# A change to a kernel

A Trainium2 kernel in raw Bass. Each change is traced through the code before it is run; then its result is given, and at the end why.

## The inputs

From the reference program:

~~~python
kernel_name = 'mk_cond_resid_d2_seqx_r4_3ade89'
~~~

The reference program's inputs, by name, type and shape:

~~~text
x: float32 [128, 64, 1024]
cond_128: float32 [128, 128]
fside_S_0: float32 [64]
L0_cond_weight: float32 [64, 16, 9]
L0_cond_c_weight: float32 [64, 128]
L1_cond_W0: float32 [128, 128]
L1_cond_b0: float32 [128]
L1_cond_W1: float32 [128, 128]
L1_cond_b1: float32 [128]
L1_cond_W2: float32 [128, 8]
L1_cond_b2: float32 [8]
L1_cond_weight: float32 [8, 64, 64, 1]
L1_cond_bias_k: float32 [8, 64]
~~~

## The kernel

This version passes the check below.

~~~python
from contextlib import ExitStack
import numpy as np
import concourse.bass as bass
from concourse import mybir
F32 = mybir.dt.float32
F32R = mybir.dt.float32r
I32 = mybir.dt.int32
ALU = mybir.AluOpType
ACT = mybir.ActivationFunctionType
AX = mybir.AxisListType
P = 128
NS, C, L = 128, 64, 1024
G, TAPS, PAD = 4, 9, 4
CG = C // G
KQ = 4
PH = 8
NJ = L // PH
JB = NJ // 32
CC = CG // KQ
SG = 2 * G
S = 4
NB = NS // S
PR = S // 2
NP = NS // 2
KE = 8
D = 128
XW = PAD + L
TJ = NJ + 1
BANK = 512
EX = 2 * KE + 1
AO = P // EX
AGG = -(-(C + 1) // AO)
AGG_OUT = [min(AO, C - AO * a) for a in range(AGG)]
MLP_PARTS = {"condt": NS, "w0": D, "w1": D, "w2": KE, "b0": 1, "b1": 1, "fside": 1,
             "smask": 2,
             "parity": 2,
             "pairs": NP,
             "turn": AO,
             "ones": P, "b2": KE}
MLP_COLS = sum(MLP_PARTS.values())
def build(nc, x, conv_w, mlp, cond_w, mix_w, edge_bits, out):
    ctx = ExitStack()
    with ctx:
        def sb(name, shape, dt=F32):
            return ctx.enter_context(nc.sbuf_tensor(name, shape, dt))
        def ps(name, shape):
            return ctx.enter_context(nc.psum_tensor(name, shape, F32))
        def sem(name):
            return ctx.enter_context(nc.semaphore(name))
        xin = [sb(f"xin{i}", [P, PR, XW]) for i in range(2)]
        xcol = sb("xcol", [P, JB, PH, CC, PR, SG])
        xph = [sb(f"xph{i}", [P, S, G, TJ]) for i in range(2)]
        xhi = [sb(f"xhi{i}", [P, S, G, TJ], F32R) for i in range(2)]
        xlo = [sb(f"xlo{i}", [P, S, G, TJ], F32R) for i in range(2)]
        ycol = sb("ycol", [P, PR * JB, PH * CC, 2, G])
        ynat = [sb(f"ynat{i}", [P, PR, L]) for i in range(2)]
        zout = [sb(f"zout{i}", [P, PR, L]) for i in range(2)]
        mixt = sb("mixt", [P, CG, G, NP])
        mixv = [sb(f"mixv{i}", [P, PR, P]) for i in range(2)]
        wraw = sb("wraw", [P, 2 * G + 2, P])
        whi = sb("whi", [P, 2, G, P], F32R)
        wlo = sb("wlo", [P, 2, G, P], F32R)
        wsum = wraw[:, 0:2 * G].rearrange("p (b g) c -> p b g c", b=2)
        residual = wraw[:, 2 * G:]
        mixw = sb("mixw", [AO * EX, AGG, P])
        mlps = sb("mlps", [P, MLP_COLS])
        cut = dict(zip(MLP_PARTS, np.cumsum([0, *MLP_PARTS.values()])))
        condt, w0s, w1s, w2s, b0s, b1s, fsides, smask, parity, pairs, turn, ones, b2s = (
            mlps[:, cut[n]:cut[n] + MLP_PARTS[n]] for n in MLP_PARTS)
        cws = sb("cws", [P, 2, P])
        ebits = sb("ebits", [P, 2], I32)
        warm = sb("warm", [P, 1])
        h1, h2 = sb("h1", [P, NS]), sb("h2", [P, NS])
        negmax, esum, erec = sb("negmax", [P, 1]), sb("esum", [P, 1]), sb("erec", [P, 1])
        expv = sb("expv", [P, KE])
        att = sb("att", [P, AO, EX])
        attt = sb("attt", [AO * EX, AO, NP])
        beta = sb("beta", [P, 2, NP])
        gam = [sb(f"gam{i}", [P, PR]) for i in range(2)]
        yps = [ps(f"yps{g}", [P, 2, PR * NJ]) for g in range(G)]
        zps = ps("zps", [P, L])
        gps = ps("gps", [P, BANK])
        sps = ps("sps", [P, BANK])
        x_in = [sem(f"x_in{i}") for i in range(2)]
        x_first = sem("x_first")
        z_out = [sem(f"z_out{i}") for i in range(2)]
        mlp_in, cw_in, w_in, e_in, mix_in = (sem(n) for n in (
            "mlp_in", "cw_in", "w_in", "e_in", "mix_in"))
        wrapped_0 = sem("wrapped_0")
        wrapped = sem("wrapped")
        cols_made = sem("cols_made")
        turned = sem("turned")
        edged = sem("edged")
        hi_made = sem("hi_made")
        lo_made = sem("lo_made")
        conv_done = sem("conv_done")
        ycol_made = sem("ycol_made")
        ynat_made = sem("ynat_made")
        mixv_made = sem("mixv_made")
        gam_mm = sem("gam_mm")
        gam_made = sem("gam_made")
        mix_done = sem("mix_done")
        z_made = sem("z_made")
        zeroed = sem("zeroed")
        w_sum = sem("w_sum")
        w_hi, w_lo = sem("w_hi"), sem("w_lo")
        mm = sem("mm")
        act_mlp = sem("act_mlp")
        soft = sem("soft")
        beta_mm = sem("beta_mm")
        beta_made = sem("beta_made")
        agg_mm = sem("agg_mm")
        agg_out = sem("agg_out")
        def x_rows(t, pair):
            return t.rearrange("(n s) (g c) l -> n c (s g) l", s=2, g=G)[bass.ds(pair, 1)].rearrange(
                "n c q l -> (n c) q l")
        def yflat(g):
            return yps[g][:].rearrange("p s j -> p (s j)")
        block = ctx.enter_context(nc.Block())
        @block.sync
        def _(sp):
            def load(n, slot):
                if not (isinstance(n, int) and n < 2):
                    sp.wait_ge(cols_made, 2 * n - 2)
                for r in range(PR):
                    sp.dma_start(xin[slot][:, r, PAD:], x_rows(x, 2 * n + r)).then_inc(x_in[slot], 16)
            def store(n, slot, pairs=range(PR)):
                for r in pairs:
                    sp.wait_ge(z_made, 2 * n + r + 1)
                    sp.dma_start(x_rows(out, 2 * n + r), zout[slot][:, r]).then_inc(z_out[slot], 16)
            for r in range(PR):
                sp.dma_start(xin[0][:, r, PAD:], x_rows(x, r)).then_inc((x_first, x_in[0])[r], 16)
            sp.dma_start(mlps[:], mlp).then_inc(mlp_in, 16)
            sp.dma_start(wraw[:], conv_w).then_inc(w_in, 16)
            load(1, 1)
            sp.dma_start(cws[:], cond_w).then_inc(cw_in, 16)
            sp.dma_start(mixw[:], mix_w).then_inc(mix_in, 16)
            for n in range(2, 6):
                load(n, n % 2)
            store(0, 0)
            with sp.Fori(1, NB // 2 - 2) as i:
                for c in range(2):
                    load(2 * i + c + 4, c)
                    store(2 * i + c - 1, 1 - c)
            for n in range(NB - 5, NB - 1):
                store(n, n % 2)
            store(NB - 1, 1, [0])
            for h in range(2):
                sp.wait_ge(z_made, 2 * NB + h)
                sp.dma_start(x_rows(out, NP - 1)[:, :, BANK * h:BANK * h + BANK],
                             zout[1][:, 1, BANK * h:BANK * h + BANK]).then_inc(z_out[1], 16)
            for slot in range(2):
                sp.wait_ge(z_out[slot], 32 * (NB // 2) + 16 * slot)
        @block.gpsimd
        def _(pool):
            def low(n, slot):
                for h in range(2):
                    pool.wait_ge(hi_made, 2 * n + h + 1)
                    g = slice(2 * h, 2 * h + 2)
                    nc.gpsimd.tensor_tensor(xlo[slot][:, :, g], xph[slot][:, :, g], xhi[slot][:, :, g].bitcast(F32),
                                            ALU.subtract).then_inc(lo_made, 1)
            def matrices(n, slot):
                if not (isinstance(n, int) and n < 2):
                    pool.wait_ge(mix_done, 2 * n - 2)
                for r in range(PR):
                    nc.gpsimd.tensor_tensor(
                        mixv[slot][:, r].rearrange("p (c s g) -> p c s g", c=CG, s=2),
                        mixt[:, :, :, bass.ds(2 * n + r, 1)].rearrange("p c g o -> p c o g").broadcast_to([P, CG, 2, G]),
                        smask.unsqueeze(1).unsqueeze(3).broadcast_to([P, CG, 2, G]),
                        ALU.mult).then_inc(mixv_made, 1)
            nc.gpsimd.memset(warm[:], 0.0).then_inc(zeroed, 1)
            for r in range(PR):
                pool.wait_ge((x_first, x_in[0])[r], 16)
                nc.gpsimd.tensor_copy(xin[0][:, r, 0:PAD], xin[0][:, r, L:]).then_inc(wrapped_0, 1)
            low(0, 0)
            low(1, 1)
            pool.wait_ge(agg_out, AGG)
            matrices(0, 0)
            low(2, 0)
            matrices(1, 1)
            with pool.Fori(1, NB // 2 - 1) as i:
                for c in range(2):
                    low(2 * i + c + 1, 1 - c)
                    matrices(2 * i + c, c)
            low(NB - 1, 1)
            matrices(NB - 2, 0)
            matrices(NB - 1, 1)
        @block.scalar
        def _(act):
            act.dma_start(ebits[:], edge_bits).then_inc(e_in, 16)
            def wrap(n, slot):
                act.wait_ge(x_in[slot], 16 * n + 16)
                nc.scalar.activation(xin[slot][:, :, 0:PAD], xin[slot][:, :, L:], ACT.Copy).then_inc(wrapped, 1)
            def high(n, slot, halves=range(2)):
                act.wait_ge(edged, n + 1)
                for h in halves:
                    if not (isinstance(n, int) and n < 2):
                        act.wait_ge(conv_done, 4 * n - 6 + 2 * h)
                    g = slice(2 * h, 2 * h + 2)
                    nc.scalar.activation(xhi[slot][:, :, g], xph[slot][:, :, g], ACT.Copy).then_inc(hi_made, 1)
            def bias(n, slot, r):
                act.wait_ge(gam_mm, 2 * n + r + 1)
                nc.scalar.activation(gam[slot][:, r:r + 1], gps[:, 2 * slot + r:2 * slot + r + 1], ACT.Identity,
                                     bias=beta[:, 1, bass.ds(2 * n + r, 1)]).then_inc(gam_made, 1)
                act.wait_ge(gam_made, 2 * n + r + 1)
            def place(slot, r, at, product):
                size = product.shape[1]
                return nc.scalar.activation(
                    zout[slot][:, r, at:at + size].rearrange("p (b j q) -> p b q j", j=32, q=PH),
                    product.rearrange("p (b q j) -> p b q j", j=32, q=PH), ACT.Identity, bias=gam[slot][:, r:r + 1])
            def evacuate(n, slot, pairs=range(PR)):
                for r in pairs:
                    bias(n, slot, r)
                    act.wait_ge(mix_done, 2 * n + r + 1)
                    if r == 0 and not (isinstance(n, int) and n < 2):
                        act.wait_ge(z_out[slot], 32 * (n // 2) if isinstance(n, int) else 16 * n - 16 * slot)
                    place(slot, r, 0, zps[:]).then_inc(z_made, 1)
            def gather(a):
                act.wait_ge(agg_mm, a + 1)
                nc.scalar.activation(mixt[:].rearrange("p c g b -> p (c g b)")[:, AO * NP * a:AO * NP * a + NP * AGG_OUT[a]],
                                     zps[:, BANK * (a % 2):BANK * (a % 2) + NP * AGG_OUT[a]], ACT.Copy).then_inc(agg_out, 1)
            act.wait_ge(zeroed, 1)
            nc.scalar.activation(warm[:], warm[:], ACT.Gelu)
            act.wait_ge(mlp_in, 16)
            act.wait_ge(mm, 1)
            nc.scalar.activation(h1[:], sps[:, 0:NS], ACT.Gelu, bias=b0s).then_inc(act_mlp, 1)
            act.wait_ge(mm, 2)
            nc.scalar.activation(h2[:], sps[:, NS:2 * NS], ACT.Gelu, bias=b1s).then_inc(act_mlp, 1)
            high(0, 0, [0])
            act.wait_ge(w_sum, 1)
            nc.scalar.activation(whi[:], wsum, ACT.Copy).then_inc(w_hi, 1)
            act.wait_ge(soft, 1)
            nc.scalar.activation(expv[:], sps[:, 2 * NS:2 * NS + KE], ACT.Exp, bias=negmax[:],
                                 accum_out=esum[:]).then_inc(act_mlp, 1)
            wrap(1, 1)
            high(0, 0, [1])
            wrap(2, 0)
            high(1, 1)
            act.wait_ge(beta_mm, 1)
            nc.scalar.activation(beta[:, 0], gps[:, NP:2 * NP], ACT.Identity, bias=fsides).then_inc(beta_made, 1)
            wrap(3, 1)
            for a in range(AGG):
                gather(a)
            last = BANK * ((AGG - 1) % 2) + NP * AGG_OUT[-1]
            nc.scalar.activation(beta[:, 1], zps[:, last:last + NP], ACT.Copy).then_inc(beta_made, 1)
            high(2, 0)
            act.wait_ge(beta_made, 2)
            def around(n, slot):
                wrap(n + 4, slot)
                evacuate(n, slot)
                high(n + 3, 1 - slot)
            for n in range(2):
                around(n, n)
            with act.Fori(1, NB // 2 - 2) as i:
                for c in range(2):
                    around(2 * i + c, c)
            evacuate(NB - 4, 0)
            high(NB - 1, 1)
            evacuate(NB - 3, 1)
            evacuate(NB - 2, 0, [0])
            bias(NB - 2, 0, 1)
            act.wait_ge(mix_done, 2 * NB - 2)
            place(0, 1, 0, yflat(0))
            place(0, 1, BANK, yflat(1)).then_inc(z_made, 1)
            evacuate(NB - 1, 1, [0])
            bias(NB - 1, 1, 1)
            for h in range(2):
                act.wait_ge(mix_done, 2 * NB + h)
                place(1, 1, BANK * h, yflat(2 + h)).then_inc(z_made, 1)
        @block.vector
        def _(dve):
            def columns(n, slot, r):
                if isinstance(n, int) and n < 1:
                    dve.wait_ge(wrapped_0, r + 1)
                elif r == 0:
                    dve.wait_ge(wrapped, n)
                    dve.wait_ge(turned, n)
                nc.vector.transpose(
                    xcol[:, :, :, :, r].rearrange("q b p c h -> q (b p) c h"),
                    xin[slot][:, r, 0:L].rearrange("q (b j p) -> q b p j", j=32, p=PH)).then_inc(cols_made, 1)
            def phases(n, slot):
                dve.wait_ge(cols_made, 2 * n + 2)
                if not (isinstance(n, int) and n < 2):
                    dve.wait_ge(lo_made, 2 * n - 2)
                nc.vector.transpose(
                    xph[slot][:, :, :, 0:NJ].rearrange("q s g (b j) -> q b (s g) j", j=32),
                    xcol[:].rearrange("q b p c r h -> q b (r h) (p c)")).then_inc(turned, 1)
            def edges(n, slot):
                v = xph[slot][:].bitcast(I32).rearrange("q s g j -> q j (s g)")
                dve.wait_ge(turned, n + 1)
                nc.vector.tensor_tensor(v[:, NJ::-NJ], v[:, 0:1].broadcast_to([P, 2, S * G]),
                                        ebits[:].unsqueeze(2).broadcast_to([P, 2, S * G]),
                                        ALU.bitwise_and).then_inc(edged, 1)
            def y_columns(n, g):
                dve.wait_ge(conv_done, 4 * n + g + 1)
                if g == 0 and not (isinstance(n, int) and n < 1):
                    dve.wait_ge(ynat_made, n)
                nc.vector.transpose(ycol[:, :, :, :, g].rearrange("q b c s -> q s b c"),
                                    yps[g][:].rearrange("q s (b j) -> q s b j", j=32)).then_inc(ycol_made, 1)
            def y_natural(n, slot):
                dve.wait_ge(ycol_made, 4 * n + 4)
                if not (isinstance(n, int) and n < 2):
                    dve.wait_ge(mix_done, 2 * n - 2)
                nc.vector.transpose(ynat[slot].rearrange("q r c -> q (r c)"),
                                    ycol[:].rearrange("q b c s g -> q (b c s g)")).then_inc(ynat_made, 1)
            def ahead(n, slot):
                for r in range(PR):
                    columns(n, slot, r)
                phases(n, slot)
                edges(n, slot)
            dve.wait_ge(e_in, 16)
            ahead(0, 0)
            dve.wait_ge(w_in, 16)
            nc.vector.tensor_tensor(wsum, wsum, residual.unsqueeze(2).broadcast_to([P, 2, G, P]),
                                    ALU.add).then_inc(w_sum, 1)
            dve.wait_ge(mm, 3)
            nc.vector.tensor_reduce(negmax[:], sps[:, 2 * NS:2 * NS + KE], AX.X, ALU.max, negate=True).then_inc(soft, 1)
            dve.wait_ge(w_hi, 1)
            nc.vector.tensor_tensor(wlo[:], wsum, whi[:].bitcast(F32), ALU.subtract).then_inc(w_lo, 1)
            dve.wait_ge(act_mlp, 3)
            nc.vector.reciprocal(erec[:], esum[:]).then_inc(soft, 1)
            nc.vector.tensor_copy(att[:, :, 2 * KE], parity[:, 0:1].broadcast_to([P, AO])).then_inc(soft, 1)
            dve.wait_ge(soft, 2)
            for k in range(2):
                nc.vector.tensor_scalar(att[:, :, KE * k:KE * k + KE], expv[:].unsqueeze(1).broadcast_to([P, AO, KE]),
                                        erec[:], parity[:, k:k + 1], ALU.mult, ALU.mult).then_inc(soft, 1)
            for r in range(PR):
                columns(1, 1, r)
            dve.wait_ge(mm, 4)
            nc.vector.tensor_tensor(attt[:], sps[0:AO * EX, 3 * NS:3 * NS + NP].unsqueeze(1).broadcast_to([AO * EX, AO, NP]),
                                    turn[0:AO * EX].unsqueeze(2).broadcast_to([AO * EX, AO, NP]), ALU.mult).then_inc(soft, 1)
            phases(1, 1)
            edges(1, 1)
            def step(n, slot, more=True):
                if more:
                    columns(n + 2, slot, 0)
                y_columns(n, 0)
                if more:
                    columns(n + 2, slot, 1)
                for g in range(1, G):
                    y_columns(n, g)
                if more:
                    phases(n + 2, slot)
                y_natural(n, slot)
                if more:
                    edges(n + 2, slot)
            for n in range(2):
                step(n, n)
            with dve.Fori(1, NB // 2 - 1) as i:
                for c in range(2):
                    step(2 * i + c, c)
            for n in range(NB - 2, NB):
                step(n, n % 2, more=False)
        @block.tensor
        def _(pe):
            pe.wait_ge(mlp_in, 16)
            nc.tensor.matmul(sps[:, 0:NS], w0s, condt, start=True, stop=True).then_inc(mm, 1)
            pe.wait_ge(act_mlp, 1)
            nc.tensor.matmul(sps[:, NS:2 * NS], w1s, h1[:], start=True, stop=True).then_inc(mm, 1)
            pe.wait_ge(act_mlp, 2)
            nc.tensor.matmul(sps[:, 2 * NS:2 * NS + KE], h2[:], w2s, start=True, stop=False)
            nc.tensor.matmul(sps[:, 2 * NS:2 * NS + KE], ones[0:1], b2s[0:1], start=False, stop=True).then_inc(mm, 1)
            pe.wait_ge(cw_in, 16)
            for k in range(2):
                last = nc.tensor.matmul(gps[:, NP:2 * NP], cws[:, k], condt[:, k::2], start=k == 0, stop=k == 1)
            last.then_inc(beta_mm, 1)
            def aggregate(a):
                if a >= 2:
                    pe.wait_ge(agg_out, a - 1)
                n = min(AO, C + 1 - AO * a)
                nc.tensor.matmul(zps[:, BANK * (a % 2):BANK * (a % 2) + NP * n].rearrange("p (o b) -> p o b", o=n),
                                 mixw[:, a], attt[:, 0:n], start=True, stop=True).then_inc(agg_mm, 1)
            def conv(n, slot, g):
                if g % 2 == 0:
                    pe.wait_ge(lo_made, 2 * n + g // 2 + 1)
                if not (isinstance(n, int) and n < 1):
                    pe.wait_ge(ycol_made, 4 * n - 3 + g)
                parts = [(wlo, xhi), (whi, xlo), (whi, xhi)]
                for i, (w, v) in enumerate(parts):
                    for b in range(2):
                        last = nc.tensor.matmul(yps[g][:].rearrange("p s (r j) -> p s r j", r=PR), w[:, b, g],
                                                v[slot][:, :, g, b:b + NJ].rearrange("p (r s) j -> p s r j", r=PR),
                                                start=i + b == 0, stop=i == 2 and b == 1)
                last.then_inc(conv_done, 1)
            def mix(n, slot, r, banks=(), each=False):
                if r == 0:
                    pe.wait_ge(ynat_made, n + 1)
                pe.wait_ge(mixv_made, 2 * n + r + 1)
                if isinstance(n, int) and n + r < 1:
                    pe.wait_ge(beta_made, 2)
                else:
                    pe.wait_ge(gam_made, 2 * n + r)
                nc.tensor.matmul(gps[:, 2 * slot + r:2 * slot + r + 1], mixv[slot][:, r], beta[:, 0, bass.ds(2 * n + r, 1)],
                                 start=True, stop=True).then_inc(gam_mm, 1)
                if isinstance(n, int) and n == NB - 1 and r == 0:
                    pe.wait_ge(z_made, 2 * n - 1)
                elif not banks and not (isinstance(n, int) and n < 1 and r == 0):
                    pe.wait_ge(z_made, 2 * n + r)
                for h in range(2):
                    last = nc.tensor.matmul(yflat(banks[h]) if banks else zps[:, BANK * h:BANK * h + BANK],
                                            mixv[slot][:, r], ynat[slot][:, r, BANK * h:BANK * h + BANK],
                                            start=True, stop=True)
                    if each or h == 1:
                        last.then_inc(mix_done, 1)
            def both(n, slot):
                conv(n, slot, 2)
                conv(n, slot, 3)
                for r in range(PR):
                    mix(n - 1, 1 - slot, r)
                    conv(n + 1, 1 - slot, r)
            pe.wait_ge(w_lo, 1)
            conv(0, 0, 0)
            pe.wait_ge(soft, 5)
            nc.tensor.matmul(sps[0:AO * EX, 3 * NS:3 * NS + NP], att[:].rearrange("p o e -> p (o e)"), pairs, start=True, stop=True).then_inc(mm, 1)
            for g in range(1, G):
                conv(0, 0, g)
            pe.wait_ge(soft, 6)
            pe.wait_ge(mix_in, 16)
            for a in range(AGG):
                if a in (3, 5, 7):
                    conv(1, 1, (a - 3) // 2)
                aggregate(a)
            conv(1, 1, 3)
            for r in range(PR):
                mix(0, 0, r)
                conv(2, 0, r)
            with pe.Fori(1, NB // 2 - 1) as i:
                both(2 * i, 0)
                both(2 * i + 1, 1)
            both(NB - 2, 0)
            conv(NB - 1, 1, 2)
            conv(NB - 1, 1, 3)
            mix(NB - 2, 0, 0)
            pe.wait_ge(ycol_made, 4 * NB - 2)
            mix(NB - 2, 0, 1, banks=(0, 1))
            mix(NB - 1, 1, 0)
            mix(NB - 1, 1, 1, banks=(2, 3), each=True)
def constants():
    k, r = np.arange(P) // 32, np.arange(P) % 32
    phase, cc = r // CC, r % CC
    alike = (k[:, None] == k) & (cc[:, None] == cc)
    gap = phase[:, None] - phase
    residual = np.stack([alike & (gap == TAPS // 2), alike & (gap + PH == TAPS // 2)], 1)
    s = np.arange(P) // G % 2
    smask = s[:, None] == np.arange(2)
    parity = np.arange(NS)[:, None] % 2 == np.arange(2)
    pairs = np.arange(NS)[:, None] // 2 == np.arange(NP)
    turn = np.arange(P)[:, None] // EX == np.arange(AO)
    ebits = -np.stack([phase < PAD, phase >= PAD], 1).astype(np.int32)
    return residual.astype(np.float32), smask, parity, pairs, turn, ebits
def rows(v):
    v = v.reshape(-1, G, CG).transpose(0, 2, 1)[:, :, None, :]
    return np.broadcast_to(v, (v.shape[0], CG, 2, G)).reshape(-1, P)
def by_sample(v):
    s = np.arange(P) // G % 2
    return np.stack([np.where(s == k, v, np.zeros_like(v)) for k in range(2)])
def conv_places(w):
    w = w.reshape(G, KQ, CC, KQ, CC, TAPS).transpose(3, 4, 0, 1, 2, 5)
    at = np.zeros((KQ, PH, CC, 2, G, KQ, PH, CC), w.dtype)
    for b in range(2):
        for p in range(PH):
            for q in range(PH):
                if 0 <= p - q + PH * b < TAPS:
                    at[:, p, :, b, :, :, q, :] = w[..., p - q + PH * b]
    return at.reshape(P, 2 * G, P)
def kernel(**inputs):
    import concourse.bacc as bacc
    from concourse.bass_utils import run_bass_kernel_spmd
    a = {n: np.asarray(v) for n, v in inputs.items()}
    residual, smask, parity, pairs, turn, ebits = constants()
    out_c = a["L1_cond_weight"].reshape(KE, G, CG, C).transpose(0, 2, 1, 3).reshape(KE * C, C)
    mix_w = by_sample(rows(out_c).reshape(KE, C, P))
    bias_k = by_sample(rows(a["L1_cond_bias_k"]))[:, :, None]
    same = rows(np.eye(C, dtype=np.float32).reshape(G, CG, C).transpose(1, 0, 2).reshape(C, C))
    experts = np.concatenate([mix_w, bias_k], 2).reshape(2 * KE, C + 1, P)
    identity = np.concatenate([same, np.zeros((1, P), np.float32)])[None]
    mix_w = np.zeros((EX, AGG * AO, P), np.float32)
    mix_w[:, :C + 1] = np.concatenate([experts, identity])
    mix_w = mix_w.reshape(EX, AGG, AO, P).transpose(2, 0, 1, 3).reshape(AO * EX, AGG, P)
    mlp = np.zeros((P, MLP_COLS), np.float32)
    at = 0
    for name, v in {
            "condt": a["cond_128"].T, "w0": a["L1_cond_W0"], "w1": a["L1_cond_W1"], "w2": a["L1_cond_W2"],
            "b0": a["L1_cond_b0"][:, None], "b1": a["L1_cond_b1"][:, None], "fside": rows(a["fside_S_0"]).T,
            "smask": smask, "parity": parity, "pairs": pairs, "turn": turn, "ones": np.ones((1, P)), "b2": a["L1_cond_b2"][None]}.items():
        mlp[:len(v), at:at + MLP_PARTS[name]] = v
        at += MLP_PARTS[name]
    arrays = {
        "x": a["x"], "conv_w": np.concatenate([conv_places(a["L0_cond_weight"]), residual], 1), "mlp": mlp,
        "cond_w": by_sample(rows(a["L0_cond_c_weight"].T)).transpose(1, 0, 2),
        "mix_w": mix_w, "ebits": ebits,
    }
    arrays = {f"in_{n}": np.ascontiguousarray(v) for n, v in arrays.items()}
    nc = bacc.Bacc("TRN2", target_bir_lowering=False, num_devices=1)
    args = [nc.dram_tensor(n, v.shape, mybir.dt.from_np(v.dtype), kind="ExternalInput").ap() for n, v in arrays.items()]
    args.append(nc.dram_tensor("out", (NS, C, L), F32, kind="ExternalOutput").ap())
    build(nc, *args)
    r = run_bass_kernel_spmd(nc, [arrays], core_ids=[0])
    return r.results[0]["out"]
~~~

## The check

Each version is built for the chip and then run in the instruction-level simulator with its race detector on. The run must end, and the outputs must be finite and agree with the reference within bounds. A version can fail by a data race, a semaphore race, a deadlock, NaN or inf, wrong values, a read of memory that it has not written, or a refusal by the build. The simulator fills memory that was never written with NaN and refuses most reads of bytes that still belong to an earlier tile. The race detector takes semaphore waits and drains, with what follows from them, as order. Queue order serves between TensorE's matmuls and transposes, except in the row-tile case below; on another engine it does not order a compute instruction's write after an earlier compute instruction's read, whatever the distance. It also counts as data races, when nothing orders them, two engines on one PSUM bank and 32-partition quadrant, reads included; two matmuls from different row tiles of one tiling mode into one bank and quadrant; and two Pool instructions in which different Q7 cores both read or both write the same 16 partitions, the cores being counted from each operand's start partition. A wait on an engine's compute instruction covers its earlier compute instructions. Most reads of SBUF or PSUM bytes last written under another tensor's name are refused, padding included.

## Change 1, to the kernel above

~~~diff
--- before.py
+++ after.py
@@ -33,12 +33,13 @@
 AGG_OUT = [min(AO, C - AO * a) for a in range(AGG)]
 MLP_PARTS = {"condt": NS, "w0": D, "w1": D, "w2": KE, "b0": 1, "b1": 1, "fside": 1,
              "smask": 2,
+             "bounds": 4,
              "parity": 2,
              "pairs": NP,
              "turn": AO,
              "ones": P, "b2": KE}
 MLP_COLS = sum(MLP_PARTS.values())
-def build(nc, x, conv_w, mlp, cond_w, mix_w, edge_bits, out):
+def build(nc, x, conv_w, mlp, cond_w, mix_w, out):
     ctx = ExitStack()
     with ctx:
         def sb(name, shape, dt=F32):
@@ -65,10 +66,10 @@
         mixw = sb("mixw", [AO * EX, AGG, P])
         mlps = sb("mlps", [P, MLP_COLS])
         cut = dict(zip(MLP_PARTS, np.cumsum([0, *MLP_PARTS.values()])))
-        condt, w0s, w1s, w2s, b0s, b1s, fsides, smask, parity, pairs, turn, ones, b2s = (
+        condt, w0s, w1s, w2s, b0s, b1s, fsides, smask, bounds, parity, pairs, turn, ones, b2s = (
             mlps[:, cut[n]:cut[n] + MLP_PARTS[n]] for n in MLP_PARTS)
         cws = sb("cws", [P, 2, P])
-        ebits = sb("ebits", [P, 2], I32)
+        edge = [sb(f"edge{i}", [P, 2, S * G]) for i in range(2)]
         warm = sb("warm", [P, 1])
         h1, h2 = sb("h1", [P, NS]), sb("h2", [P, NS])
         negmax, esum, erec = sb("negmax", [P, 1]), sb("esum", [P, 1]), sb("erec", [P, 1])
@@ -84,12 +85,13 @@
         x_in = [sem(f"x_in{i}") for i in range(2)]
         x_first = sem("x_first")
         z_out = [sem(f"z_out{i}") for i in range(2)]
-        mlp_in, cw_in, w_in, e_in, mix_in = (sem(n) for n in (
-            "mlp_in", "cw_in", "w_in", "e_in", "mix_in"))
+        mlp_in, cw_in, w_in, mix_in = (sem(n) for n in (
+            "mlp_in", "cw_in", "w_in", "mix_in"))
         wrapped_0 = sem("wrapped_0")
         wrapped = sem("wrapped")
         cols_made = sem("cols_made")
         turned = sem("turned")
+        capped = sem("capped")
         edged = sem("edged")
         hi_made = sem("hi_made")
         lo_made = sem("lo_made")
@@ -153,6 +155,14 @@
                 sp.wait_ge(z_out[slot], 32 * (NB // 2) + 16 * slot)
         @block.gpsimd
         def _(pool):
+            def edges(n, slot):
+                v = xph[slot][:].rearrange("q s g j -> q j (s g)")
+                bound = [bounds[:, 2 * k:2 * k + 2].unsqueeze(2).broadcast_to([P, 2, S * G]) for k in range(2)]
+                pool.wait_ge(turned, n + 1)
+                nc.gpsimd.tensor_tensor(edge[slot][:], v[:, 0:1].broadcast_to([P, 2, S * G]), bound[0],
+                                        ALU.min).then_inc(capped, 1)
+                pool.wait_ge(capped, n + 1)
+                nc.gpsimd.tensor_tensor(v[:, NJ::-NJ], edge[slot][:], bound[1], ALU.max).then_inc(edged, 1)
             def low(n, slot):
                 for h in range(2):
                     pool.wait_ge(hi_made, 2 * n + h + 1)
@@ -172,22 +182,27 @@
             for r in range(PR):
                 pool.wait_ge((x_first, x_in[0])[r], 16)
                 nc.gpsimd.tensor_copy(xin[0][:, r, 0:PAD], xin[0][:, r, L:]).then_inc(wrapped_0, 1)
+            pool.wait_ge(mlp_in, 16)
+            edges(0, 0)
             low(0, 0)
+            edges(1, 1)
             low(1, 1)
+            edges(2, 0)
             pool.wait_ge(agg_out, AGG)
             matrices(0, 0)
             low(2, 0)
             matrices(1, 1)
+            edges(3, 1)
             with pool.Fori(1, NB // 2 - 1) as i:
                 for c in range(2):
                     low(2 * i + c + 1, 1 - c)
                     matrices(2 * i + c, c)
+                    edges(2 * i + c + 2, c)
             low(NB - 1, 1)
             matrices(NB - 2, 0)
             matrices(NB - 1, 1)
         @block.scalar
         def _(act):
-            act.dma_start(ebits[:], edge_bits).then_inc(e_in, 16)
             def wrap(n, slot):
                 act.wait_ge(x_in[slot], 16 * n + 16)
                 nc.scalar.activation(xin[slot][:, :, 0:PAD], xin[slot][:, :, L:], ACT.Copy).then_inc(wrapped, 1)
@@ -285,12 +300,6 @@
                 nc.vector.transpose(
                     xph[slot][:, :, :, 0:NJ].rearrange("q s g (b j) -> q b (s g) j", j=32),
                     xcol[:].rearrange("q b p c r h -> q b (r h) (p c)")).then_inc(turned, 1)
-            def edges(n, slot):
-                v = xph[slot][:].bitcast(I32).rearrange("q s g j -> q j (s g)")
-                dve.wait_ge(turned, n + 1)
-                nc.vector.tensor_tensor(v[:, NJ::-NJ], v[:, 0:1].broadcast_to([P, 2, S * G]),
-                                        ebits[:].unsqueeze(2).broadcast_to([P, 2, S * G]),
-                                        ALU.bitwise_and).then_inc(edged, 1)
             def y_columns(n, g):
                 dve.wait_ge(conv_done, 4 * n + g + 1)
                 if g == 0 and not (isinstance(n, int) and n < 1):
@@ -307,8 +316,6 @@
                 for r in range(PR):
                     columns(n, slot, r)
                 phases(n, slot)
-                edges(n, slot)
-            dve.wait_ge(e_in, 16)
             ahead(0, 0)
             dve.wait_ge(w_in, 16)
             nc.vector.tensor_tensor(wsum, wsum, residual.unsqueeze(2).broadcast_to([P, 2, G, P]),
@@ -330,7 +337,6 @@
             nc.vector.tensor_tensor(attt[:], sps[0:AO * EX, 3 * NS:3 * NS + NP].unsqueeze(1).broadcast_to([AO * EX, AO, NP]),
                                     turn[0:AO * EX].unsqueeze(2).broadcast_to([AO * EX, AO, NP]), ALU.mult).then_inc(soft, 1)
             phases(1, 1)
-            edges(1, 1)
             def step(n, slot, more=True):
                 if more:
                     columns(n + 2, slot, 0)
@@ -342,8 +348,6 @@
                 if more:
                     phases(n + 2, slot)
                 y_natural(n, slot)
-                if more:
-                    edges(n + 2, slot)
             for n in range(2):
                 step(n, n)
             with dve.Fori(1, NB // 2 - 1) as i:
@@ -446,8 +450,9 @@
     parity = np.arange(NS)[:, None] % 2 == np.arange(2)
     pairs = np.arange(NS)[:, None] // 2 == np.arange(NP)
     turn = np.arange(P)[:, None] // EX == np.arange(AO)
-    ebits = -np.stack([phase < PAD, phase >= PAD], 1).astype(np.int32)
-    return residual.astype(np.float32), smask, parity, pairs, turn, ebits
+    kept = np.stack([phase < PAD, phase >= PAD], 1)
+    bounds = np.concatenate([np.where(kept, np.inf, 0), np.where(kept, -np.inf, 0)], 1)
+    return residual.astype(np.float32), smask, bounds, parity, pairs, turn
 def rows(v):
     v = v.reshape(-1, G, CG).transpose(0, 2, 1)[:, :, None, :]
     return np.broadcast_to(v, (v.shape[0], CG, 2, G)).reshape(-1, P)
@@ -467,7 +472,7 @@
     import concourse.bacc as bacc
     from concourse.bass_utils import run_bass_kernel_spmd
     a = {n: np.asarray(v) for n, v in inputs.items()}
-    residual, smask, parity, pairs, turn, ebits = constants()
+    residual, smask, bounds, parity, pairs, turn = constants()
     out_c = a["L1_cond_weight"].reshape(KE, G, CG, C).transpose(0, 2, 1, 3).reshape(KE * C, C)
     mix_w = by_sample(rows(out_c).reshape(KE, C, P))
     bias_k = by_sample(rows(a["L1_cond_bias_k"]))[:, :, None]
@@ -482,13 +487,13 @@
     for name, v in {
             "condt": a["cond_128"].T, "w0": a["L1_cond_W0"], "w1": a["L1_cond_W1"], "w2": a["L1_cond_W2"],
             "b0": a["L1_cond_b0"][:, None], "b1": a["L1_cond_b1"][:, None], "fside": rows(a["fside_S_0"]).T,
-            "smask": smask, "parity": parity, "pairs": pairs, "turn": turn, "ones": np.ones((1, P)), "b2": a["L1_cond_b2"][None]}.items():
+            "smask": smask, "bounds": bounds, "parity": parity, "pairs": pairs, "turn": turn, "ones": np.ones((1, P)), "b2": a["L1_cond_b2"][None]}.items():
         mlp[:len(v), at:at + MLP_PARTS[name]] = v
         at += MLP_PARTS[name]
     arrays = {
         "x": a["x"], "conv_w": np.concatenate([conv_places(a["L0_cond_weight"]), residual], 1), "mlp": mlp,
         "cond_w": by_sample(rows(a["L0_cond_c_weight"].T)).transpose(1, 0, 2),
-        "mix_w": mix_w, "ebits": ebits,
+        "mix_w": mix_w,
     }
     arrays = {f"in_{n}": np.ascontiguousarray(v) for n, v in arrays.items()}
     nc = bacc.Bacc("TRN2", target_bir_lowering=False, num_devices=1)
~~~

### Trace

1. The hunks, in order.
- `MLP_PARTS` gains `"bounds": 4`, so later columns of `mlps` shift by 4. `build` loses `edge_bits`.
- `ebits` goes, and `edge` appears: two tiles `[P, 2, S * G]` = `[128, 2, 16]` fp32.
- Semaphore `e_in` goes and `capped` appears.
- Pool gets `edges`: a `min` into `edge[slot]`, then a `max` into columns NJ and 0 of `xph[slot]`. It is called for 0, 1, 2, 3 and in the loop for `2 * i + c + 2`, with `pool.wait_ge(mlp_in, 16)` in front.
- ACT loses the `ebits` DMA.
- DVE loses `edges` and its calls, the `e_in` wait, and the wait on `turned` inside `edges`.
- The host code builds `bounds` with infinities.

2. Host layout. `kept` is `[128, 2]`, and `bounds` is `[128, 4]`: columns 0–1 hold +inf or 0, columns 2–3 hold -inf or 0. The dict puts `bounds` between `smask` and `parity`, as `MLP_PARTS` and the unpacking do. `constants()` returns six values and six are unpacked, in matching order. The float32 `mlp` holds infinities exactly. The argument list and `build`'s signature both drop the bits.

3. Arithmetic. In `edges`, `bound[0]` is columns 0–1 and `bound[1]` columns 2–3. A kept element gives min(x, inf) = x, then max(x, -inf) = x. A dropped one gives min(x, 0), then max(that, 0) = 0. `v[:, NJ::-NJ]` visits j = 128, then j = 0, so j = 128 gets the rows with `phase < PAD` and j = 0 those with `phase >= PAD`. That equals the old mask. Copying through `edge` also keeps the j = 0 source intact until both copies are taken.

4. Do infinities reach anything else? TensorE reads `w0s`, `condt`, `w1s`, `w2s`, `ones`, `b2s` and `pairs`; ACT reads `b0s`, `b1s`, `fsides`; Pool reads `smask`; DVE reads `parity` and `turn`. Each is its own slice, so no product meets an infinity. The only instructions touching `bounds` are the DMA and the two Pool ops, and their results are finite. A scan that objects to an infinite operand remains an open risk: the printed lines show none.

5. Operands. All are SBUF fp32 starting at partition 0 over 128 partitions, so core k stays on partitions 16k to 16k+15. Shapes are `[128, 2, 16]`: v steps -128 and 129 elements, bounds steps 1 and 0. GpSimd touches no PSUM. `xph` column 0 is written by `phases`, `edge` by the `min`, and `bounds` by the DMA awaited on `mlp_in`. Nothing reads `edge` earlier.

6. Same-engine order on Pool. The `max` reads `edge[slot]` and overwrites v column 0, which the `min` read. `pool.wait_ge(capped, n + 1)` stands between, and `capped` rises once per n, in order: 1, 2, ..., 32. Both hazards close.

7. Could the next use of a slot collide? For n = 2, the `min` overwrites `edge[0]`, read by the `max` of n = 0. Pool waits `turned` >= 3. `phases(2)` waited `lo_made` >= 2, which `low(0)` gave after `hi_made`, which ACT gave after `edged` >= 1. That orders the old `max`, `high(0)` and `low(0)` before the new writes, column 128 included. For n = 31 the same chain is `lo_made` >= 60, covering `low(29)`. `phases` overwriting column 0 of slot 0 is covered by the same wait.

8. Readers after. `high(n)` waits `edged` >= n + 1, so it follows the `max`, which follows `turned`. `low(n)` waits `hi_made`, so it follows both. Is the removed DVE wait on `turned` missed? `columns` still has `dve.wait_ge(turned, n)` at r = 0 before rewriting `xcol`; for n = 1 it waits 1. `y_columns` and `y_natural` touch neither `xcol` nor `xph`. `parity` on DVE follows `mm` >= 3, and PE waited `mlp_in` first.

9. Startup deadlock. Pool: `edges(0)` needs `turned` 1, reached after `wrapped_0` 2, which Pool gave earlier. `low(0)` needs `hi_made` 2; ACT passes `w_sum` and `soft` 1, which need DVE and PE work without Pool. `edges(1)` needs `turned` 2, and DVE waits `mm` 4 first; PE issues that matmul after `conv(0, 0, 0)`, needing `lo_made` 1, already given by `low(0)`. `low(1)` then follows `high(1)` on `edged` 2. `edges(2)` needs `turned` 3, hence `y_columns(0, 3)` and `conv_done` 4; PE needs `lo_made` 2, given. It precedes the `agg_out` wait, but the `lo_made` 4 that PE needs among the aggregates comes from `low(1)`, ahead of `edges(2)`.

10. Is `edges(3)` too early or late? It needs `turned` 4, so `conv_done` 8, whose last part `conv(1, 1, 3)` follows the aggregates and needs no further Pool result. `high(3)` in `around(0)` needs `edged` 4; the `evacuate(0)` ahead of it needs `matrices(0)`, already issued. No cycle.

11. Loop, n = 2: `low(3)` needs `hi_made` 8, after `edged` 4. `matrices(2)` needs `mix_done` 2. `edges(4)` needs `turned` 5: `columns(4)` needs `wrapped` 4 from `around(0)`, and `y_columns(2, 3)` needs `conv_done` 12, hence `lo_made` 6 from `low(2)`, and `mix(0)` with `mixv_made` 2. All precede. In general `edges(n + 2)` needs `low(n)`, `matrices(n - 2)` and `high(n)` on `edged` n + 1, each behind earlier Pool work.

12. Last trips. The exclusive bound gives i up to 14, n up to 29, so `edges(31)` runs last and `low(31)` follows. DVE's steps do `phases` up to 31. `edged` totals 32 against ACT's last wait of 32.

13. Space. `edge` adds 256 bytes and `mlps` 16 per partition; `ebits` frees 8. The sum is about 156 KiB, well below 208 KiB.

14. Weighing. No ordered hazard stays open and no cycle appears. The riskiest new access is the `max` writing `xph` columns 128 and 0, closed behind by `capped` and `turned`, and ahead by `edged`. The remaining doubt is the infinite constants and Pool's `min`/`max`, on which the Trainium skill does not say more. The forecast is a pass.

Verdict before the run: it passes the check (chance of passing: 77 in 100).

### Result

The version was refused by the build.

~~~text
AssertionError: tensor_tensor on nc.gpsimd: min with in0 dt.float32, in1 dt.float32 and out dt.float32 has no Pool-engine datapath: with a floating-point out the Pool engine runs only pow, or add, subtract and mult on floating-point inputs (neuron-cc: NCC_IBIR766 "the Pool engine only supports pow/add/subtract/mult for float TensorTensor", or NCC_IXCG966 / NCC_IXCG083 when in0 is a 32- or 64-bit integer); use nc.vector.tensor_tensor
  line 502, in kernel: build(nc, *args)
  line 156, in build: @block.gpsimd
  line 186, in _: edges(0, 0)
  line 162, in edges: nc.gpsimd.tensor_tensor(edge[slot][:], v[:, 0:1].broadcast_to([P, 2, S * G]), bound[0],
~~~

## Trying a fix

The build refuses the first `nc.gpsimd.tensor_tensor` in the new `edges`, reached at line 162 from `edges(0, 0)` at line 186. Its `in0`, `in1` and out are float32 and its operation is `ALU.min`; with a floating-point out a Pool `tensor_tensor` takes only pow, or add, subtract and mult on floating-point inputs. The change set this off by moving the masking to Pool as a clamp. The second instruction, with `ALU.max`, has the same slip. Step 14 only doubted these operations. A repair has to select with allowed operations and keep the work on Pool: multiply by 1 or 0 into `edge[slot]`, then add 0 while writing back. The infinite constants must go too, since a finite nonzero value times infinity is infinite. Going back to `nc.vector` would undo the move.

~~~diff
--- before.py
+++ after.py
@@ -161,7 +161,7 @@
                 pool.wait_ge(turned, n + 1)
                 nc.gpsimd.tensor_tensor(edge[slot][:], v[:, 0:1].broadcast_to([P, 2, S * G]), bound[0],
-                                        ALU.min).then_inc(capped, 1)
+                                        ALU.mult).then_inc(capped, 1)
                 pool.wait_ge(capped, n + 1)
-                nc.gpsimd.tensor_tensor(v[:, NJ::-NJ], edge[slot][:], bound[1], ALU.max).then_inc(edged, 1)
+                nc.gpsimd.tensor_tensor(v[:, NJ::-NJ], edge[slot][:], bound[1], ALU.add).then_inc(edged, 1)
             def low(n, slot):
                 for h in range(2):
@@ -452,5 +452,5 @@
     turn = np.arange(P)[:, None] // EX == np.arange(AO)
     kept = np.stack([phase < PAD, phase >= PAD], 1)
-    bounds = np.concatenate([np.where(kept, np.inf, 0), np.where(kept, -np.inf, 0)], 1)
+    bounds = np.concatenate([kept, np.zeros_like(kept)], 1)
     return residual.astype(np.float32), smask, bounds, parity, pairs, turn
 def rows(v):
~~~

Both instructions now use float operations that the message allows. For finite x, x * 1 + 0 keeps its value and x * 0 + 0 gives zero, so the mask is unchanged. `bounds` keeps four columns, so no layout or count moves. Waits on `turned`, `capped` and `edged` stay as traced, with Pool's increments in order. The remaining risk is a fault that the build refusal hid, such as a race or deadlock in the moved edge work; the recount finds none. Chance of passing: 88 in 100.

The patched version passed the check.

The run confirms the repair in the simulator: `ALU.mult` and `ALU.add` are built, and the moved edge work ends without a reported race, deadlock or wrong value; the patched version was not run on a chip. The patch cures the fault and adds no order. It keeps the move to Pool, `edge` and `capped`, and gives up the clamp by infinities and the sign of a kept -0.0, which becomes +0.0. It also needs finite data: a dropped infinite x would be multiplied by 0 and give NaN, where the clamp would have given 0.

## Why change 1 failed

The rule comes from the build's message: for a float output, a Pool `tensor_tensor` is limited to a short list of operations, and `min` and `max` are not on it. Before the change, the mask ran on DVE as `ALU.bitwise_and` on an `I32` view. Pool's own `tensor_tensor` calls, in `low` and `matrices`, used `ALU.subtract` and `ALU.mult`, both permitted.

The trace in hindsight. Step 5 left out the deciding test. It tested memory, dtype, start partition, core map, strides and PSUM for the two Pool instructions, but never tested `ALU.min` and `ALU.max` against what Pool executes on floats. Step 14 named "Pool's `min`/`max`" as a doubt and still forecast a pass. The printed code gave a hint only: every `nc.gpsimd.tensor_tensor` in the version before the change uses `ALU.subtract` or `ALU.mult`, and the change brought in two new operations on that engine. Knowing the builder's operation list settles it.

Step 5 also says `v` steps "-128 and 129 elements". Those are the steps of the `max` output; the `min` reads `v[:, 0:1]` broadcast, with step 0 in place of -128.

The failing version was never simulated, since no program was built. The patched version keeps its waits, semaphores and tiles, and its pass agrees with the conclusion of steps 6 to 11 that no race and no cycle is left.

To carry over. When elementwise work moves from `nc.vector` to `nc.gpsimd`, check the ALU operation together with the dtypes: by this message, a Pool `tensor_tensor` with a floating-point output takes only pow, or add, subtract and mult on floating-point inputs.
